# A change to a kernel

A Trainium2 kernel in raw Bass. Each change is traced through the code before it is run; then its result is given, and at the end why.

## The inputs

From the reference program:

~~~python
kernel_name = 'mk_decoder_preln_d2_seqx_r4_310a38'
~~~

The reference program's inputs, by name, type and shape:

~~~text
x: float32 [2, 1024, 256]
ctx_1024: float32 [2, 154, 256]
mask_SxS2_bk0: bool [1024, 154]
L0_attn_norm_g: float32 [256]
L0_attn_norm_b: float32 [256]
L0_attn_qw: float32 [256, 256]
L0_attn_kw: float32 [256, 256]
L0_attn_vw: float32 [256, 256]
L0_attn_ow: float32 [256, 256]
L0_attn_ob: float32 [256]
L0_attn_ffn_norm_g: float32 [256]
L0_attn_ffn_norm_b: float32 [256]
L0_attn_w1: float32 [512, 256]
L0_attn_b1: float32 [512]
L0_attn_w2: float32 [256, 512]
L0_attn_b2: float32 [256]
L0_xattn_w_q: float32 [256, 256]
L0_xattn_w_k: float32 [256, 256]
L0_xattn_w_v: float32 [256, 256]
L0_xattn_w_o: float32 [256, 256]
L0_ffn_rhs: float32 [256, 256]
L1_attn_Wq: float32 [256, 256]
L1_attn_Wk: float32 [256, 256]
L1_attn_Wv: float32 [256, 512]
L1_attn_Wg: float32 [256, 512]
L1_attn_gk_w1: float32 [256, 16]
L1_attn_gk_w2: float32 [16, 256]
L1_attn_gk_b: float32 [256]
L1_attn_Wo: float32 [512, 256]
L1_attn_rms_w: float32 [128]
L1_xattn_wq: float32 [256, 256]
L1_xattn_wk: float32 [256, 256]
L1_xattn_wv: float32 [256, 256]
L1_xattn_wo: float32 [256, 256]
L1_ffn_w1: float32 [1024, 256]
L1_ffn_conv_w: float32 [1024, 1, 3]
L1_ffn_conv_b: float32 [1024]
L1_ffn_w2: float32 [256, 1024]
~~~

## The kernel

This version passes the check below. Parts that the changes do not touch are left out, as marked.

~~~python
from contextlib import ExitStack
import math
import numpy as np
import concourse.bass as bass
from concourse import mybir
F32 = mybir.dt.float32
BF16 = mybir.dt.bfloat16
U8 = mybir.dt.uint8
ALU = mybir.AluOpType
ACT = mybir.ActivationFunctionType
AXX = mybir.AxisListType.X
P = 128
B, T, D = 2, 1024, 256
N = B * T
NT = N // P
BLK = 512
NB = N // BLK
SUB = BLK // P
KD = D // P
H, DH = 16, 16
NP = H // 2
# ... lines 22 to 36 left out
ONE = 1
def gammas():
    g = np.exp(np.linspace(math.log(1 / 32), math.log(1 / 512), H).astype(np.float32)).astype(np.float32)
# ... lines 40 to 92 left out
    def link(self, ins):
        self.n += 1
        ins.then_inc(self.sem, 1)
        self.eng.wait_ge(self.sem, self.off + (self.base + self.n) + ONE)
# ... lines 97 to 113 left out
def tokens(i, s=0, n=1, width=D):
    return bass.ds(i * (SUB * width) + s * width, n * width)
def normalise(nc, R, dve, i, xn, last_sem):
    for s in range(SUB):
        ins = nc.vector.tensor_scalar(
            xn[:, s * D:(s + 1) * D], R.x[:, tokens(i, s)],
            R.mv[:, bass.ds(i * (2 * SUB) + 2 * s, 1)], R.rstd[:, bass.ds(i * SUB + s, 1)],
# ... lines 121 to 130 left out
def block_stats(nc, R, chain, carrier, i):
# ... lines 132 to 139 left out
    chain.link(nc.vector.tensor_scalar(R.mv[:, bass.ds(i * (2 * SUB), 2 * SUB)], R.st_mv[:, :], 1.0, None, ALU.mult))
def rstd_stage(nc, R, name, loaded=False):
    R.sem.next_stage()
    with ExitStack() as ctx:
        var_ready = R.sem(f"{name}_var_ready")
        own = R.sem(f"{name}_own")
        rstd_done = R.sem(f"{name}_rstd_done")
        block = ctx.enter_context(nc.Block())
        @block.vector
        def _(dve):
            if loaded:
                dve.wait_ge(R.s_w, R.all_w)
                dve.wait_ge(R.s_r, R.all_r)
                dve.wait_ge(R.s_c, FIRST_DMAS)
            nc.vector.tensor_scalar(R.rv[:, :], R.mv[:, :].rearrange("p (t c) -> p t c", c=2)[:, :, 1],
                                    EPS, None, ALU.add).then_inc(own, 1)
            dve.wait_ge(own, 1 + ONE)
            nc.vector.reciprocal(R.rv[:, :], R.rv[:, :]).then_inc(var_ready, 1)
        @block.scalar
        def _(act):
            act.wait_ge(var_ready, 1 + ONE)
            nc.scalar.activation(R.rstd[:, :], R.rv[:, :], ACT.Sqrt).then_inc(rstd_done, 1)
def load_stage(nc, R, A):
    R.sem.next_stage()
    with ExitStack() as ctx:
        own = R.sem("load_own")
        shift_rows = ctx.enter_context(nc.sbuf_tensor("shift_rows", [16, 4 * PAIR], F32))
        carrier = R.sem("load_carrier")
        block = ctx.enter_context(nc.Block())
        @block.gpsimd
        def _(pool):
            pool.wait_ge(R.s_c, FIRST_DMAS)
            nc.gpsimd.tensor_copy(R.ident_b[:, :], R.t["ident"][:, :])
            nc.gpsimd.tensor_copy(R.shift_rows[0:16, :], shift_rows[:, :])
        @block.sync
        def _(sp):
            for b in range(B):
                sp.dma_start(R.x[:, b * (NT // B) * D:(b + 1) * (NT // B) * D].rearrange("p (t d) -> p t d", d=D),
                             A["x"][b, :, :].rearrange("(t p) d -> p t d", p=P)).then_inc(R.s_x[b], 16)
# ... lines 179 to 184 stand in the diff
            for b in range(B):
                dve.wait_ge(R.s_x[b], 16)
                with dve.Fori(0, NB // B) as i:
# ... lines 188 to 197 stand in the diff
        def sem(n):
            return (R.sem(f"{name}_{n}"))
        def sb(n, w):
            return ctx.enter_context(nc.sbuf_tensor(f"{name}_{n}", [P, w], F32))
        own, moments_ready, groups_ready, var_ready, rstd_ready = (
            sem(n) for n in ("own", "moments_ready", "groups_ready", "var_ready", "rstd_ready"))
        cmv, gin, gm, tmp, gr = sb("cmv", 8), sb("gin", 8), sb("gm", 8), sb("tmp", 4), sb("gr", 4)
        ps = ctx.enter_context(nc.psum_tensor(f"{name}_ps", [P, 512], F32))
        block = ctx.enter_context(nc.Block())
        v = lambda t: t[:, :].rearrange("p (q c) -> p q c", c=2)
        @block.vector
        def _(dve):
            chain = Chain(dve, own)
            chain.begin(0, 15)
            for q in range(4):
                chain.link(nc.vector.bn_aggr(cmv[:, 2 * q:2 * q + 2], R.cst[:, 12 * q:12 * q + 12]))
            chain.link(nc.vector.tensor_tensor(v(gin)[:, :, 1], v(cmv)[:, :, 0], v(cmv)[:, :, 0], ALU.mult))
            chain.link(nc.vector.tensor_tensor(v(gin)[:, :, 1], v(gin)[:, :, 1], v(cmv)[:, :, 1], ALU.add))
            nc.vector.tensor_copy(v(gin)[:, :, 0], v(cmv)[:, :, 0]).then_inc(moments_ready, 1)
            dve.wait_ge(groups_ready, 1 + ONE)
            chain.link(nc.vector.tensor_copy(gm[:, :], ps[:, 0:8]))
            chain.link(nc.vector.tensor_tensor(tmp[:, :], v(gm)[:, :, 0], v(gm)[:, :, 0], ALU.mult))
            chain.link(nc.vector.tensor_tensor(tmp[:, :], v(gm)[:, :, 1], tmp[:, :], ALU.subtract))
            chain.link(nc.vector.tensor_scalar(tmp[:, :], tmp[:, :], EPS, None, ALU.add))
            nc.vector.reciprocal(tmp[:, :], tmp[:, :]).then_inc(var_ready, 1)
            dve.wait_ge(rstd_ready, 1 + ONE)
            for k in range(KD):
                chain.link(nc.vector.tensor_scalar(gr[:, 2 * k:2 * k + 2], gr[:, 2 * k:2 * k + 2],
                                                   gn[:, k:k + 1], None, ALU.mult))
            chain.link(nc.vector.tensor_tensor(tmp[:, :], v(gm)[:, :, 0], gr[:, :], ALU.mult))
            wide = lambda t: t.unsqueeze(2).to_broadcast([P, 4, 2])
            chain.link(nc.vector.tensor_copy(R.g_scale[:, :].rearrange("p (q c) -> p q c", c=2), wide(gr[:, :])))
            for k in range(KD):
                ins = nc.vector.tensor_scalar(
                    R.g_shift[:, 4 * k:4 * k + 4].rearrange("p (q c) -> p q c", c=2),
                    tmp[:, 2 * k:2 * k + 2].unsqueeze(2).to_broadcast([P, 2, 2]), -1.0, gn[:, 2 + k:3 + k],
                    ALU.mult, ALU.add)
            chain.link(ins)
        @block.tensor
        def _(pe):
            pe.wait_ge(moments_ready, 1 + ONE)
            nc.tensor.matmul(ps[:, 0:8], R.t["group_mean"][:, :], gin[:, :], start=True, stop=True).then_inc(groups_ready, 1)
        @block.scalar
        def _(act):
            act.wait_ge(var_ready, 1 + ONE)
            nc.scalar.activation(gr[:, :], tmp[:, :], ACT.Sqrt).then_inc(rstd_ready, 1)
def to_channels_stage(nc, R, A):
    R.sem.next_stage()
    with ExitStack() as ctx:
        def sem(n):
            return (R.sem(f"ch_{n}"))
        xn_ready, y_saved, turned, xt_saved, own, carrier = (sem(n) for n in ("xn_ready", "y_saved", "turned", "xt_saved", "own", "carrier"))
        xn = ctx.enter_context(nc.sbuf_tensor("ch_xn", [P, SUB * D], F32))
        ps = ctx.enter_context(nc.psum_tensor("ch_ps", [P, 2, 512], F32))
# ... lines 252 to 258 stand in the diff
                dve.wait_ge(turned, i * 2 + ONE)
                dve.wait_ge(y_saved, i + ONE)
                normalise(nc, R, dve, i, xn, xn_ready)
            def channel_stats(i):
                dve.wait_ge(xt_saved, i * 2 + 2 + ONE)
                carried(dve, carrier)
                for k in range(KD):
                    ins = nc.vector.bn_stats(R.cst[:, bass.ds(i * 6 + k * 24, 6)], R.xt[:, bass.ds(i * BLK + k * N, BLK)])
                ins.then_inc(own, 1)
            normal(0)
            with dve.Fori(0, NB - 1) as i:
                normal(i + 1)
                channel_stats(i)
            channel_stats(NB - 1)
        @block.gpsimd
        def _(pool):
            pool.wait_ge(R.s_c, FIRST_DMAS)
            with pool.Fori(0, NB) as i:
                pool.wait_ge(xn_ready, i + 1 + ONE)
                nc.gpsimd.tensor_tensor(
                    R.y[:, tokens(i, 0, SUB)].rearrange("p (s d) -> p s d", d=D),
                    xn[:, :].rearrange("p (s d) -> p s d", d=D),
                    R.t["ob"][:, :].unsqueeze(1).to_broadcast([P, SUB, D]), ALU.add).then_inc(y_saved, 1)
        @block.tensor
        def _(pe):
            pe.wait_ge(R.s_c, FIRST_DMAS)
            with pe.Fori(0, NB) as i:
                pe.wait_ge(xn_ready, i + 1 + ONE)
                for k in range(KD):
                    pe.wait_ge(xt_saved, i * 2 + ONE)
                    for s in range(SUB):
                        ins = nc.tensor.transpose(ps[:, k, s * P:(s + 1) * P], xn[:, s * D + k * P:s * D + (k + 1) * P], R.t["ident"][:, :])
                    ins.then_inc(turned, 1)
        @block.scalar
        def _(act):
            with act.Fori(0, NB) as i:
                for k in range(KD):
                    act.wait_ge(turned, i * 2 + k + 1 + ONE)
                    nc.scalar.activation(R.xt[:, bass.ds(i * BLK + k * N, BLK)], ps[:, k, :], ACT.Copy).then_inc(xt_saved, 1)
RET_HEAD = "X J R K0".split()
RET_CHUNKS = "S0 O0 K1 A0 S1 Y0 O1 K2 T0 A1 S2 Y1 O2 K3 T1 A2 S3 Y2 O3 T2 A3".split()
RET_TURN = "X J Y3 T3 R K0 B".split()
RET_TAIL = "Y3 T3 B".split()
def retention_stage(nc, R):
    R.sem.next_stage()
    with ExitStack() as ctx:
        def sem(n):
            return (R.sem(f"ret_{n}"))
        def sb(n, w):
            return ctx.enter_context(nc.sbuf_tensor(f"ret_{n}", [P, w], F32))
        (xg_ready, q_ready, qk_ready, q_saved, k_saved, qd_ready, qn_ready, qroot_ready, kv_ready, ktok_saved, kroot_ready, v_ready,
         s_ready, a_ready, o_ready, o_saved, su_ready, state_ready, y_ready, y_made, yt_ready, yt_saved, y_kept, upd_own, own, rk_own, rq_own, carrier) = (
            sem(n) for n in "xg_ready q_ready qk_ready q_saved k_saved qd_ready qn_ready qroot_ready kv_ready ktok_saved kroot_ready v_ready "
            "s_ready a_ready o_ready o_saved su_ready state_ready y_ready y_made yt_ready yt_saved y_kept upd_own own rk_own rq_own carrier".split())
# ... lines 313 to 326 left out
        def schedule(eng):
            for st in RET_HEAD:
                yield st[0], 0, 0, 0
            with eng.Fori(0, NB - 1) as i:
                for st in RET_CHUNKS + RET_TURN:
                    s = int(st[1:] or 0)
                    ii = i + 1 if st in ("X", "J", "R", "K0") else i
                    yield st[0], s, ii, ii * SUB + s
            for st in RET_CHUNKS + RET_TAIL:
                s = int(st[1:] or 0)
                yield st[0], s, NB - 1, (NB - 1) * SUB + s
        @block.vector
        def _(dve):
            dve.wait_ge(R.s_r, R.all_r)
# ... lines 341 to 343 left out
            for st, s, i, c in schedule(dve):
                b = s % 2
                if st == "X":
                    dve.wait_ge(kv_ready, i * SUB + ONE)
                    for k in range(KD):
                        ins = nc.vector.tensor_scalar(
                            xg[:, k * BLK:(k + 1) * BLK], R.xt[:, bass.ds(i * BLK + k * N, BLK)],
                            R.g_scale[:, bass.ds(i + k * 4, 1)], R.g_shift[:, bass.ds(i + k * 4, 1)], ALU.mult, ALU.add)
                    ins.then_inc(xg_ready, 1)
                    dve.wait_ge(state_ready, i * (SUB + 1) + ONE)
                    nc.vector.tensor_scalar(state[:, :], state[:, :], W["keep"][:, bass.ds(i, 1)], None, ALU.mult).then_inc(state_ready, 1)
# ... lines 355 to 360 left out
                elif st == "R":
# ... lines 362 to 365 left out
                    nc.vector.reciprocal(rq[:, :], rq[:, :]).then_inc(rq_own, 1)
                elif st == "K":
# ... lines 368 to 371 left out
                    nc.vector.reciprocal(rk[:, :], rk[:, :]).then_inc(rk_own, 1)
# ... lines 373 to 404 left out
                elif st == "B":
                    dve.wait_ge(yt_saved, i * SUB + SUB + ONE)
                    carried(dve, carrier)
                    for k in range(KD):
                        ins = nc.vector.bn_stats(R.cst[:, bass.ds(i * 6 + k * 24, 6)], R.xt[:, bass.ds(i * BLK + k * N, BLK)])
                    ins.then_inc(own, 1)
        @block.gpsimd
        def _(pool):
            pool.wait_ge(R.s_r, R.all_r)
# ... lines 414 to 426 left out
        def _(pe):
            pe.wait_ge(R.s_r, R.all_r)
            for st, s, i, c in schedule(pe):
                b = s % 2
                if st == "J":
                    pe.wait_ge(xg_ready, i + 1 + ONE)
# ... lines 433 to 480 left out
                elif st == "A":
# ... lines 482 to 496 left out
                    pe.wait_ge(yt_saved, c + ONE)
                    for kk in range(KD):
                        ins = nc.tensor.matmul(ps[:, Y, 0:D], ot[:, kk * P:(kk + 1) * P], W["ow"][:, kk * D:(kk + 1) * D],
                                               start=(kk == 0), stop=(kk == KD - 1))
                    ins.then_inc(y_ready, 1)
                elif st == "T":
                    pe.wait_ge(y_made, c + 1 + ONE)
                    for k in range(KD):
                        ins = nc.tensor.transpose(ps[:, Y, k * P:(k + 1) * P], ynew[:, k * P:(k + 1) * P], W["ident"][:, :])
                    ins.then_inc(yt_ready, 1)
        @block.scalar
        def _(act):
            for st, s, i, c in schedule(act):
                if st == "J":
                    act.wait_ge(s_ready, i * SUB + ONE)
                    act.wait_ge(qd_ready, i + ONE)
                    act.wait_ge(q_ready, i + 1 + ONE)
                    nc.scalar.activation(qt[:, :].rearrange("p (k n) -> p k n", k=KD), ps[:, 0:2, :], ACT.Copy)
                    nc.scalar.activation(qsq[:, :].rearrange("p (k n) -> p k n", k=KD), ps[:, 0:2, :], ACT.Square).then_inc(q_saved, 1)
                elif st == "R":
                    act.wait_ge(qn_ready, i + 1 + ONE)
                    act.wait_ge(rq_own, 2 * i + ONE)
                    nc.scalar.activation(qroot[:, :], ps[:, Y, 0:SUB], ACT.Sqrt).then_inc(qroot_ready, 1)
                elif st == "K":
                    act.wait_ge(kv_ready, c + 1 + ONE)
                    act.wait_ge(su_ready, c + ONE)
                    act.wait_ge(v_ready, c + ONE)
                    nc.scalar.activation(ktok[:, :], ps[:, KV, 0:D], ACT.Copy)
                    nc.scalar.activation(ksq[:, :], ps[:, KV, 0:D], ACT.Square, accum_out=kn2[:, 0:1]).then_inc(ktok_saved, 1)
                    act.wait_ge(ktok_saved, c + 1 + ONE)
                    nc.scalar.activation(kroot[:, :], kn2[:, :], ACT.Sqrt).then_inc(kroot_ready, 1)
                elif st == "A":
                    act.wait_ge(o_ready, c + 1 + ONE)
                    act.wait_ge(y_ready, c + ONE)
                    nc.scalar.activation(ot[:, :], ps[:, O, 0:D], ACT.Copy).then_inc(o_saved, 1)
                elif st == "T":
                    act.wait_ge(yt_ready, c + 1 + ONE)
# ... lines 534 to 540 stand in the diff
        def sem(n):
            return (R.sem(f"ffn_{n}"))
        def sb(n, w):
            return ctx.enter_context(nc.sbuf_tensor(f"ffn_{n}", [P, w], F32))
        xg_ready, h_ready, act_ready, out_ready, xy_added, x_done, own, carrier = (
            sem(n) for n in "xg_ready h_ready act_ready out_ready xy_added x_done own carrier".split())
        HB = BLK // 2
        xg, hs = ([sb(f"{n}{h}", w) for h in range(2)] for n, w in (("xg", KD * HB), ("hs", 4 * HB)))
        ps = ctx.enter_context(nc.psum_tensor("ffn_ps", [P, 8, 512], F32))
        OUT = 4
        W = R.t
# ... lines 552 to 561 stand in the diff
        @block.vector
# ... lines 563 to 576 stand in the diff
                    if h == 1:
                        dve.wait_ge(x_done, i * 2 + 2 + ONE)
                        chain.begin(i, 3)
                        block_stats(nc, R, chain, carrier, i)
# ... lines 581 to 587 stand in the diff
        def _(pe):
            for st, h, i, n in schedule(pe):
                if st == "H":
                    pe.wait_ge(xg_ready, n + 1 + ONE)
                    for m in range(4):
                        if m == 0:
                            pe.wait_ge(act_ready, before(n) + ONE)
                        for k in range(KD):
# ... lines 596 to 602 stand in the diff
                        for m in range(4):
                            ins = nc.tensor.matmul(ps[:, OUT + h, s * D:(s + 1) * D], hs[h][:, m * HB + s * P:m * HB + (s + 1) * P],
                                                   W["w2"][:, m * D:(m + 1) * D], start=(m == 0), stop=(m == 3))
                    ins.then_inc(out_ready, 1)
        @block.scalar
        def _(act):
            for st, h, i, n in schedule(act):
                if st == "H":
                    act.wait_ge(h_ready, n + 1 + ONE)
                    act.wait_ge(out_ready, before(n) + ONE)
                    for m in range(4):
                        ins = nc.scalar.activation(hs[h][:, m * HB:(m + 1) * HB], ps[:, 2 * h + m // 2, (m % 2) * HB:(m % 2 + 1) * HB],
                                                   ACT.Silu, bias=W["b1"][:, m:m + 1])
                    ins.then_inc(act_ready, 1)
ROW0 = (0, MT[0], MT[0] + MT[1])
PROLOGUE = "X Q M0 M1 M2 M3 M4 M5 M6 M7 P".split()
UNITS = ("T0 T1 Q N0 T2 N1 M0 T3 N2 M1 T4 N3 M2 T5 M3 O W0 T6 M4 T7 M5 T8 M6 T9 M7 W1 T10 T11 F P W2".split(),
         "X T0 T1 N0 T2 N1 Q T3 N2 M0 T4 N3 M1 T5 M2 W0 T6 M3 T7 M4 T8 M5 T9 M6 W1 T10 M7 T11 F P W2".split())
EPILOGUE = "N0 N1 N2 N3 O".split()
def xattn_stage(nc, R, layer):
    zero_mask = layer == 0
    L = f"xa{layer}_"
    R.sem.next_stage()
    with ExitStack() as ctx:
        def sem(n):
            return (R.sem(L + n))
        def sb(n, w, dt=F32):
            return ctx.enter_context(nc.sbuf_tensor(L + n, [P, w], dt))
        (xn_ready, turned, xt_saved, c_copied, q_ready, q_saved, k_ready, k_saved, v_ready, v_saved,
         sc_ready, sc_copied, zero_found, sc_made, max_made, parts_ready, mt_ready, mt_saved, s_ready, nz_ready, t_ready,
         e_ready, w_ready, od_ready, o_saved, out_ready, x_done, mask_ready, mask_own, parts_own, o_own, tail_own,
         carrier, pool_carrier) = (
            sem(n) for n in "xn_ready turned xt_saved c_copied q_ready q_saved k_ready k_saved v_ready v_saved "
            "sc_ready sc_copied zero_found sc_made max_made parts_ready mt_ready mt_saved s_ready nz_ready t_ready "
            "e_ready w_ready od_ready o_saved out_ready x_done mask_ready mask_own parts_own o_own tail_own "
            "carrier pool_carrier".split())
        xn, xt, cs = sb("xn", SUB * D), sb("xt", KD * BLK), sb("cs", KD * PAIR)
# ... lines 640 to 657 left out
        def schedule(eng):
            def unit(i, kk, first=False, last=False):
                for st in UNITS[kk]:
                    letter, n = st[0], int(st[1:] or 0)
                    if letter in "XQMP":
                        ii, half = i + kk, 1 - kk
                        if last:
                            continue
                    elif letter in "NO":
                        ii, half = i - 1 + kk, 1 - kk
                        if first:
                            continue
                    else:
                        ii, half = i, kk
                    yield letter, n, ii, half, ii * 2 + half
            for st in PROLOGUE:
                yield st[0], int(st[1:] or 0), 0, 0, 0
            yield from unit(0, 0, first=True)
            with eng.Fori(0, NB - 1) as i:
                yield from unit(i, 1)
                yield from unit(i + 1, 0)
            yield from unit(NB - 1, 1, last=True)
            for st in EPILOGUE:
                yield st[0], int(st[1:] or 0), NB - 1, 1, NB * 2 - 1
        @block.vector
        def _(dve):
# ... lines 684 to 693 left out
            for st, n, i, kk, u in schedule(dve):
# ... lines 695 to 747 left out
                elif st == "N":
# ... lines 749 to 757 left out
                    quotients.link(nc.vector.reciprocal(rd[:, c], src))
                    nc.vector.tensor_tensor(ot[:, kk * BLK + n * P:kk * BLK + (n + 1) * P], ps[:, OD, c], rd[:, c], ALU.mult).then_inc(o_saved, 1)
                elif st == "O":
# ... lines 761 to 765 left out
                    dve.sem_inc(x_done, 1)
                    block_stats(nc, R, tail, carrier, i)
        @block.gpsimd
        def _(pool):
            for st, n, i, kk, u in schedule(pool):
                if st == "X":
                    pool.wait_ge(v_ready, i * 2 + ONE)
                    nc.gpsimd.tensor_copy(cs[:, :], W["ctx"][:, bass.ds(i * (KD * PAIR), KD * PAIR)]).then_inc(c_copied, 1)
                    if not zero_mask:
                        pool.wait_ge(mask_ready, i + ONE)
                        nc.gpsimd.tensor_copy(mf[:, :], W["mask"][:, bass.ds(i * (SUB * CTX), SUB * CTX)]).then_inc(mask_own, 1)
# ... lines 777 to 780 left out
                        nc.gpsimd.tensor_copy(
                            mb[:, bass.ds(i * (SUB * PAIR), SUB * PAIR)].rearrange("p (s a k) -> p s a k", s=SUB, a=2),
# ... lines 783 to 787 left out
        def _(pe):
            for st, n, i, kk, u in schedule(pe):
# ... lines 790 to 819 left out
                elif st == "M":
# ... lines 821 to 828 left out
                    for g in range(2):
                        ins = nc.tensor.matmul(ps[:, 5 + g, 0:PAIR], qt[kk][:, s * P:(s + 1) * P], kb[kk][:, (pr + g) * PAIR:(pr + g + 1) * PAIR],
                                               start=True, stop=zero_mask)
                        if not zero_mask:
                            ins = nc.tensor.matmul(ps[:, 5 + g, 0:PAIR], R.ident_b[:, :], mb[:, bass.ds(i * (SUB * PAIR) + s * PAIR, PAIR)],
# ... lines 834 to 840 left out
                elif st == "T":
# ... lines 842 to 849 left out
                    else:
                        for s in range(SUB):
                            nc.tensor.matmul(ps[0:MT[j], n % 3, s * P:(s + 1) * P],
                                             mb[:, bass.ds(i * (SUB * PAIR) + s * PAIR + ROW0[j], MT[j])], R.ident_b[:, :],
# ... lines 854 to 857 left out
                elif st == "W":
                    pe.wait_ge(weights_ready, u * 12 + 4 * n + 4 + ONE)
                    if n == 0:
                        pe.wait_ge(o_saved, u * 4 + ONE)
                        if kk == 0:
                            pe.wait_ge(x_done, i + ONE)
# ... lines 864 to 904 left out
def int8_stage(nc, R):
    R.sem.next_stage()
    with ExitStack() as ctx:
        def sem(n):
            return (R.sem(f"i8_{n}"))
        def sb(n, w, dt=F32):
            return ctx.enter_context(nc.sbuf_tensor(f"i8_{n}", [P, w], dt))
        (rs_ready, rs_row_ready, wq_ready, xq_ready, turned, xt_saved, out_ready, x_done, own, round_own, tail_own, carrier) = (
            sem(n) for n in "rs_ready rs_row_ready wq_ready xq_ready turned xt_saved out_ready x_done own round_own tail_own carrier".split())
        wmax, wrow, wf, wq = sb("wmax", KD), sb("wrow", D), sb("wf", KD * D), sb("wq", KD * D, BF16)
        winv = sb("winv", D)
        xn, am, ri, ls = sb("xn", SUB * D), sb("am", SUB), sb("ri", SUB), sb("ls", NT)
        xq, xt, sc = sb("xq", SUB * D, BF16), sb("xt", KD * BLK, BF16), sb("sc", SUB * D)
        ps = ctx.enter_context(nc.psum_tensor("i8_ps", [P, 8, 512], F32))
        W = R.t
        block = ctx.enter_context(nc.Block())
        xtp = [ps[:, k, 0:256].bitcast(BF16) for k in range(KD)]
        @block.vector
        def _(dve):
            chain = Chain(dve, own)
            chain.begin(0, 9)
            chain.link(nc.vector.tensor_reduce(wmax[:, :], W["rhs_t"][:, :].rearrange("p (k n) -> p k n", k=KD), AXX, ALU.max,
                                               apply_absolute_value=True))
            chain.link(nc.vector.tensor_scalar(wmax[:, :], wmax[:, :], 1e-12, 1.0 / 127.0, ALU.max, ALU.mult))
            dve.sem_inc(rs_ready, 1)
            dve.wait_ge(rs_row_ready, 1 + ONE)
            chain.link(nc.vector.tensor_copy(wrow[:, :], ps[:, 2, 0:D]))
            chain.link(nc.vector.reciprocal(winv[:, :], wrow[:, :]))
            chain.link(nc.vector.tensor_tensor(wf[:, :].rearrange("p (k n) -> p k n", k=KD), W["rhs"][:, :].rearrange("p (k n) -> p k n", k=KD),
                                               winv[:, :].unsqueeze(1).to_broadcast([P, KD, D]), ALU.mult))
            chain.link(nc.vector.tensor_scalar(wf[:, :], wf[:, :], MAGIC, MAGIC, ALU.add, ALU.subtract))
            chain.link(nc.vector.tensor_scalar(wf[:, :], wf[:, :], 127.0, -127.0, ALU.min, ALU.max))
            chain.link(nc.vector.tensor_copy(wq[:, :], wf[:, :]))
            dve.sem_inc(wq_ready, 1)
            chain.link(nc.vector.memset(am[:, :], 0.0))
            chain.end()
            rounding, tail = Chain(dve, round_own), Chain(dve, tail_own)
            def rounded(i):
                rounding.begin(i, 5)
                dve.wait_ge(xq_ready, i + ONE)
                for s in range(SUB):
                    ins = nc.vector.tensor_scalar(
                        xn[:, s * D:(s + 1) * D], R.x[:, tokens(i, s)],
                        R.mv[:, bass.ds(i * (2 * SUB) + 2 * s, 1)], R.rstd[:, bass.ds(i * SUB + s, 1)], ALU.subtract, ALU.mult)
# ... lines 949 to 956 stand in the diff
                rounding.link(ins)
                nc.vector.tensor_scalar(xq[:, :], xn[:, :], -MAGIC, None, ALU.add).then_inc(xq_ready, 1)
            def scaled(i):
                tail.begin(i, 5)
                dve.wait_ge(out_ready, i + 1 + ONE)
                for s in range(SUB):
                    ins = nc.vector.scalar_tensor_tensor(sc[:, s * D:(s + 1) * D], ps[:, 4 + s, 0:D], ls[:, bass.ds(i * SUB + s, 1)],
                                                         wrow[:, :], ALU.mult, ALU.mult)
                tail.link(ins)
                dve.sem_inc(x_done, 1)
                tail.link(nc.vector.tensor_tensor(R.x[:, tokens(i, 0, SUB)], sc[:, :], R.x[:, tokens(i, 0, SUB)], ALU.add))
                block_stats(nc, R, tail, carrier, i)
            rounded(0)
            with dve.Fori(0, NB - 1) as i:
                rounded(i + 1)
                scaled(i)
            scaled(NB - 1)
        @block.tensor
        def _(pe):
            pe.wait_ge(rs_ready, 1 + ONE)
            for k in range(KD):
                ins = nc.tensor.matmul(ps[:, 2, k * P:(k + 1) * P], wmax[:, k:k + 1].to_broadcast([P, P]), W["ident"][:, :], start=True, stop=True)
            ins.then_inc(rs_row_ready, 1)
            def turns(i):
                pe.wait_ge(xq_ready, i + 1 + ONE)
                pe.wait_ge(xt_saved, i + ONE)
                for k in range(KD):
                    for s in range(SUB):
                        ins = nc.tensor.transpose(xtp[k][:, s * P:(s + 1) * P], xq[:, s * D + k * P:s * D + (k + 1) * P], R.ident_b[:, :])
                ins.then_inc(turned, 1)
            def products(i):
                pe.wait_ge(xt_saved, i + 1 + ONE)
                pe.wait_ge(x_done, i + ONE)
                for s in range(SUB):
                    for k in range(KD):
                        ins = nc.tensor.matmul(ps[:, 4 + s, 0:D], xt[:, k * BLK + s * P:k * BLK + (s + 1) * P], wq[:, k * D:(k + 1) * D],
                                               start=(k == 0), stop=(k == KD - 1))
# ... lines 994 to 1006 left out
GLA_HEAD = "X 1 Q L K g N G P0 P1".split()
GLA_CHUNKS = "M0 P2 M1 P3 M2 M3".split()
GLA_TURN = "X 1 Q L K g N G t0 P0 w0 t1 P1 w1 S".split()
GLA_TAIL = "N t0 w0 t1 w1 S".split()
def gla_stage(nc, R):
    R.sem.next_stage()
    with ExitStack() as ctx:
        def sem(n):
            return (R.sem(f"gla_{n}"))
        def sb(n, w, dt=F32):
            return ctx.enter_context(nc.sbuf_tensor(f"gla_{n}", [P, w], dt))
        (xn_ready, turned, xt_saved, q_mm, q_saved, k_mm, k_saved, g1_mm, g1_saved, gl_mm, z_ready, zneg_ready,
         e_ready, l_ready, g_ready, gate_mm, gate_e, gate_ready, sums_mm, c_ready, eq_ready, q1_ready, kt_mm,
         es_ready, kd_ready, v_mm, v_saved, scores_mm, a_ready, sst_ready, su_mm, state_done, o_mm, og_ready, sq_ready,
         log_ready, rr_ready, on_ready, ot_mm, ot_saved, out_mm, x_done, own, carrier) = (
# ... lines 1022 to 1024 left out
            "log_ready rr_ready on_ready ot_mm ot_saved out_mm x_done own carrier".split())
# ... lines 1026 to 1035 left out
        def schedule(eng):
            for st in GLA_HEAD:
                s = int(st[1:] or 0)
                yield st[0], s, 0, s
            with eng.Fori(0, NB - 1) as i:
                for st in GLA_CHUNKS + GLA_TURN:
                    s = int(st[1:] or 0)
                    ii = i + 1 if st[0] in "X1QLKgNG" or st in ("P0", "P1") else i
                    yield st[0], s, ii, ii * SUB + s
            i = NB - 1
            for st in GLA_CHUNKS + GLA_TAIL:
                s = int(st[1:] or 0)
                yield st[0], s, i + (st == "N"), i * SUB + s
# ... lines 1049 to 1053 left out
        def _(dve):
# ... lines 1055 to 1060 left out
            for st, s, i, c in schedule(dve):
# ... lines 1062 to 1093 left out
                elif st == "M":
                    dve.wait_ge(state_done, c + i + ONE)
                    if s == 0:
                        nc.vector.tensor_scalar(state[:, :], state[:, :], W["keep"][:, bass.ds(i, 1)], None, ALU.mult).then_inc(state_done, 1)
# ... lines 1098 to 1124 left out
                elif st == "w":
                    dve.wait_ge(out_mm, i * 2 + s + 1 + ONE)
                    nc.vector.tensor_tensor(R.x[:, tokens(i, 2 * s, 2)], ps[:, 3, :], R.x[:, tokens(i, 2 * s, 2)], ALU.add).then_inc(x_done, 1)
                elif st == "S":
                    dve.wait_ge(x_done, i * 2 + 2 + ONE)
# ... lines 1130 to 1138 left out
        def _(pe):
            def project(bank, w, xs, signal):
# ... lines 1141 to 1144 left out
                ins.then_inc(signal, 1)
            for st, s, i, c in schedule(pe):
# ... lines 1147 to 1231 left out
                elif st == "w":
                    pe.wait_ge(ot_saved, i * 2 + s + 1 + ONE)
                    pe.wait_ge(x_done, i * 2 + s + ONE)
# ... lines 1235 to 1240 left out
        def _(act):
            for st, s, i, c in schedule(act):
# ... lines 1243 to 1272 left out
                elif st == "G":
# ... lines 1274 to 1308 left out
BN_STEPS = "h0 h1 H0 h2 H1 h3 H2 h4 H3 h5 H4 h6 H5 h7 H6 H7 R0 R1 Q0 R2 Q1 V0 R3 Q2 V1 Q3 V2 V3".split()
def bitnet_stage(nc, R):
    R.sem.next_stage()
    with ExitStack() as ctx:
        def sem(n):
            return (R.sem(f"bn_{n}"))
        def sb(n, w, dt=F32):
            return ctx.enter_context(nc.sbuf_tensor(f"bn_{n}", [P, w], dt))
        (sums_own, sums_ready, mean_ready, inv_ready, xn_own, xq_ready, turned, xt_saved, sr_ready, own, h_mm, hs_ready, t0_ready,
         tap_ready, conv_ready, f_ready, tr_mm, r_own, r_ready, q_ready, qt_mm, qt_saved, out_mm, x_done) = (
            sem(n) for n in "sums_own sums_ready mean_ready inv_ready xn_own xq_ready turned xt_saved sr_ready own h_mm hs_ready t0_ready "
            "tap_ready conv_ready f_ready tr_mm r_own r_ready q_ready qt_mm qt_saved out_mm x_done".split())
# ... lines 1321 to 1326 left out
        with ExitStack() as ctx1:
            def sb1(n, w, dt=F32):
                return ctx1.enter_context(nc.sbuf_tensor(f"bn_{n}", [P, w], dt))
            junk = sb1("junk", KD * FH)
            xn, xq, am, sc, ri = sb1("xn", SUB * D), sb1("xq", SUB * D, BF16), sb1("am", SUB), sb1("sc", SUB), sb1("ri", SUB)
# ... lines 1332 to 1338 left out
            with nc.Block() as block:
                @block.vector
                def _(dve):
                    chain = Chain(dve, xn_own)
                    with dve.Fori(0, NB) as i:
                        chain.begin(i, 5)
                        dve.wait_ge(xq_ready, i + ONE)
                        for s in range(SUB):
                            ins = nc.vector.tensor_scalar(
                                xn[:, s * D:(s + 1) * D], R.x[:, tokens(i, s)],
                                R.mv[:, bass.ds(i * (2 * SUB) + 2 * s, 1)], R.rstd[:, bass.ds(i * SUB + s, 1)], ALU.subtract, ALU.mult)
                        chain.link(ins)
                        chain.link(nc.vector.tensor_reduce(am[:, :], xn[:, :].rearrange("p (s d) -> p s d", d=D), AXX, ALU.max,
# ... lines 1352 to 1354 left out
                        chain.link(nc.vector.tensor_scalar(sc[:, :], am[:, :], 1e-5, 1.0 / 127.0, ALU.max, ALU.mult))
                        chain.link(nc.vector.reciprocal(ri[:, :], sc[:, :]))
                        for s in range(SUB):
                            ins = nc.vector.tensor_scalar(xn[:, s * D:(s + 1) * D], xn[:, s * D:(s + 1) * D], ri[:, s:s + 1], MAGIC, ALU.mult, ALU.add)
# ... lines 1359 to 1367 left out
                    nc.vector.reciprocal(winv[:, :], wm[:, :]).then_inc(inv_ready, 1)
# ... lines 1369 to 1388 left out
                def _(act):
# ... lines 1390 to 1392 left out
                    with act.Fori(0, NB) as i:
                        act.wait_ge(turned, i + 1 + ONE)
                        for k in range(KD):
                            nc.scalar.activation(xq_t[:, bass.ds(i * BLK + k * HX + 1, BLK)], ps[:, k, 0:256].bitcast(BF16), ACT.Copy)
                        act.wait_ge(sr_ready, i + 1 + ONE)
                        nc.scalar.activation(srow[:, bass.ds(i * BLK + 1, BLK)], ps[:, 2, :], ACT.Copy).then_inc(xt_saved, 1)
# ... lines 1399 to 1403 left out
        with nc.Block() as block:
            def schedule(eng):
                with eng.Fori(0, NB) as i:
                    for st in BN_STEPS:
                        n, per = int(st[1]), NC if st[0] in "hH" else SUB
                        yield st[0], n, i, i * per + n, i * per + max(n - 1, 0)
            @block.vector
            def _(dve):
                for st, c, i, n, used in schedule(dve):
                    b = c % 2
                    if st == "h":
                        dve.wait_ge(h_mm, n + 1 + ONE)
                        dve.wait_ge(conv_ready, used + ONE)
                        nc.vector.tensor_tensor(hs[b][:, 1:BLK + 1], ps[:, b, :], srow[:, bass.ds(i * BLK + 1, BLK)], ALU.mult)
                        for e in range(2):
                            ins = nc.vector.scalar_tensor_tensor(
                                hs[b][:, e * (BLK + 1):e * (BLK + 1) + 1], ps[:, HALO + b, e:e + 1], W["halo_keep"][:, bass.ds(i * 2 + e, 1)],
                                srow[:, bass.ds(i * BLK + e * (BLK + 1), 1)], ALU.mult, ALU.mult)
                        ins.then_inc(hs_ready, 1)
                    elif st == "H":
# ... lines 1424 to 1432 left out
                    elif st == "R":
# ... lines 1434 to 1437 left out
                        dve.wait_ge(x_done, i * SUB + ONE)
# ... lines 1439 to 1441 left out
                        nc.vector.reciprocal(ri2[:, c:c + 1], sc2[:, c:c + 1]).then_inc(r_own, 1)
# ... lines 1443 to 1450 left out
                    elif st == "V":
                        dve.wait_ge(out_mm, n + 1 + ONE)
                        nc.vector.scalar_tensor_tensor(R.x[:, tokens(i, c)], ps[:, OUT, 0:D], os[:, c:c + 1], R.x[:, tokens(i, c)],
                                                       ALU.mult, ALU.add).then_inc(x_done, 1)
            @block.tensor
            def _(pe):
                for st, c, i, n, used in schedule(pe):
                    b = c % 2
                    if st == "h":
# ... lines 1460 to 1462 left out
                        for k in range(KD):
                            nc.tensor.matmul(ps[:, b, :], w1q[:, k * FH + c * P:k * FH + (c + 1) * P], xq_t[:, bass.ds(i * BLK + k * HX + 1, BLK)],
                                             start=(k == 0), stop=(k == KD - 1))
                        for e in range(2):
                            for k in range(KD):
                                ins = nc.tensor.matmul(ps[:, HALO + b, e:e + 1], w1q[:, k * FH + c * P:k * FH + (c + 1) * P],
                                                       xq_t[:, bass.ds(i * BLK + k * HX + e * (BLK + 1), 1)], start=(k == 0), stop=(k == KD - 1))
# ... lines 1470 to 1485 left out
                    elif st == "V":
                        pe.wait_ge(qt_saved, n + 1 + ONE)
                        pe.wait_ge(x_done, n + ONE)
# ... lines 1489 to 1492 left out
            def _(act):
                for st, c, i, n, used in schedule(act):
# ... lines 1495 to 1497 left out
                        act.wait_ge(conv_ready, used + ONE)
                        nc.scalar.activation(t0[b][:, :], hs[b][:, 0:BLK], ACT.Identity, scale=W["conv_w"][:, 3 * c:3 * c + 1],
                                             bias=W["conv_b"][:, c:c + 1]).then_inc(t0_ready, 1)
                    elif st == "H":
                        act.wait_ge(conv_ready, n + 1 + ONE)
                        nc.scalar.activation(f[:, c * BLK:(c + 1) * BLK], f[:, c * BLK:(c + 1) * BLK], ACT.Silu).then_inc(f_ready, 1)
                    elif st == "Q":
                        act.wait_ge(qt_mm, n + 1 + ONE)
                        act.wait_ge(out_mm, used + ONE)
                        nc.scalar.activation(hqt[b][:, :], ps[:, QT, :].bitcast(BF16), ACT.Copy).then_inc(qt_saved, 1)
def store_stage(nc, R, out):
    R.sem.next_stage()
    with ExitStack() as ctx:
        stored = R.sem("stored")
        block = ctx.enter_context(nc.Block())
        @block.sync
        def _(sp):
            sp.dma_start(out.rearrange("b (t p) d -> p (b t) d", p=P),
                         R.x[:, :].rearrange("p (t d) -> p t d", d=D)).then_inc(stored, 16)
            sp.wait_ge(stored, 16 + ONE)
def program(nc, A, out, stages=99, only=None):
    R = Space()
    with ExitStack() as ctx:
        def sb(n, w, dt=F32):
            return ctx.enter_context(nc.sbuf_tensor(n, [P, w], dt))
        R.x, R.mv, R.rv, R.rstd = sb("x_res", NT * D), sb("mv", 2 * NT), sb("rv", NT), sb("rstd", NT)
        R.st, R.st_mv = sb("st", 6 * SUB), sb("st_mv", 2 * SUB)
        R.order = [n for n in A if n not in ("x", "shift_rows")]
        R.t = {n: sb(f"w_{n}", A[n].shape[1], A[n].dtype) for n in R.order}
        R.eps = R.t["eps"]
        R.ident_b, R.shift_rows = sb("ident_b", P, BF16), sb("shift_rows_b", 4 * PAIR, BF16)
        R.sem = Semaphores(nc)
        R.s_x = [ctx.enter_context(nc.semaphore(f"x{b}_loaded")) for b in range(B)]
        R.s_c, R.s_r, R.s_w = (ctx.enter_context(nc.semaphore(n)) for n in ("first_loaded", "layer0_loaded", "weights_loaded"))
        R.second = [n for n in R.order if n in SECOND]
        R.third = [n for n in R.order if n not in FIRST and n not in SECOND]
        R.all_r, R.all_w = 16 * len(R.second), 16 * len(R.third)
# ... lines 1535 to 1541 stand in the diff
            with ExitStack() as ctx2:
                def sb2(n, w, dt=F32):
                    return ctx2.enter_context(nc.sbuf_tensor(n, [P, w], dt))
                R.y, R.xt, R.cst = sb2("y_res", NT * D), sb2("xt", KD * N), sb2("cst", 48)
                R.g_scale, R.g_shift = sb2("g_scale", 8), sb2("g_shift", 8)
                to_channels_stage(nc, R, A)
                affine_stage(nc, R, "gn1", R.t["gn1"])
                retention_stage(nc, R)
                affine_stage(nc, R, "gn2", R.t["gn2"])
                ffn_stage(nc, R)
        later = (lambda: xattn_stage(nc, R, 0), lambda: int8_stage(nc, R), lambda: gla_stage(nc, R),
                 lambda: xattn_stage(nc, R, 1), lambda: bitnet_stage(nc, R))
        for n, stage in enumerate(later, 1):
            if wanted(n):
                if n != only:
                    rstd_stage(nc, R, f"ln{n}", n == 1)
                stage()
        store_stage(nc, R, out)
def rows(w):
    k = max(w.shape[0] // P, 1)
    return np.ascontiguousarray(w.reshape(k, -1, w.shape[1]).transpose(1, 0, 2).reshape(-1, k * w.shape[1]))
def cols(v):
    return np.ascontiguousarray(v.reshape(-1, P).T)
def bcast(v):
    return np.ascontiguousarray(np.broadcast_to(v[None, :], (P, v.shape[0])))
def layout(inp):
    n = {k: np.asarray(v) for k, v in inp.items()}
    f32 = constants()
    a = {"x": n["x"]}
    a["ident"], a["group_mean"] = f32.pop("ident"), f32.pop("group_mean")
    a["ob"] = bcast(n["L0_attn_ob"])
    a["gn1"] = np.concatenate([cols(n["L0_attn_norm_g"]), cols(n["L0_attn_norm_b"])], 1)
    a["gn2"] = np.concatenate([cols(n["L0_attn_ffn_norm_g"]), cols(n["L0_attn_ffn_norm_b"])], 1)
    a["qw"], a["kw"] = rows(n["L0_attn_qw"].T), rows(n["L0_attn_kw"].T)
    a["kvw"] = rows(np.concatenate([n["L0_attn_kw"].T, n["L0_attn_vw"].T], 1))
    a["ow"] = rows(n["L0_attn_ow"].T)
    a["b2"] = bcast(n["L0_attn_b2"])
    a["w1"], a["b1"], a["w2"] = rows(n["L0_attn_w1"].T), cols(n["L0_attn_b1"]), rows(n["L0_attn_w2"].T)
# ... lines 1580 to 1599 left out
def kernel(**inputs):
# ... lines 1601 to 1604 left out
    aps = {n: nc.dram_tensor(f"in_{n}", a.shape, mybir.dt.from_np(a.dtype), kind="ExternalInput").ap() for n, a in arrays.items()}
# ... lines 1606 to 1609 left out
~~~

## The check

Each version is built for the chip and then run in the instruction-level simulator with its race detector on. The run must end, and the outputs must be finite and agree with the reference within bounds. A version can fail by a data race, a semaphore race, a deadlock, NaN or inf, wrong values, a read of memory that it has not written, or a refusal by the build. The simulator fills memory that was never written with NaN and refuses most reads of bytes that still belong to an earlier tile.

## Change 1, to the kernel above

~~~diff
--- before.py
+++ after.py
@@ -179,6 +179,7 @@
             sp.dma_start(shift_rows[:, :], A["shift_rows"]).then_inc(R.s_c, 16)
             for n in FIRST[1:]:
                 sp.dma_start(R.t[n][:, :], A[n]).then_inc(R.s_c, 16)
+            load_named(R, A, sp, R.second, R.s_r)
         @block.vector
         def _(dve):
             chain = Chain(dve, own)
@@ -188,10 +189,9 @@
                     chain.begin(i, 3)
                     block_stats(nc, R, chain, carrier, i + b * (NB // B))
                     chain.end(NB // B)
-def load_rest(nc, R, A, sp):
-    for names, signal in ((R.second, R.s_r), (R.third, R.s_w)):
-        for n in names:
-            sp.dma_start(R.t[n][0:A[n].shape[0], :], A[n]).then_inc(signal, 16)
+def load_named(R, A, sp, names, signal):
+    for n in names:
+        sp.dma_start(R.t[n][0:A[n].shape[0], :], A[n]).then_inc(signal, 16)
 def affine_stage(nc, R, name, gn):
     R.sem.next_stage()
     with ExitStack() as ctx:
@@ -252,7 +252,7 @@
         block = ctx.enter_context(nc.Block())
         @block.sync
         def _(sp):
-            load_rest(nc, R, A, sp)
+            load_named(R, A, sp, R.third, R.s_w)
         @block.vector
         def _(dve):
             def normal(i):
@@ -534,7 +534,7 @@
                     for k in range(KD):
                         ins = nc.scalar.activation(R.xt[:, bass.ds(i * BLK + k * N + s * P, P)], ps[:, Y, k * P:(k + 1) * P], ACT.Copy)
                     ins.then_inc(yt_saved, 1)
-FFN_STEPS = "H1 V0 H0 V1".split()
+FFN_STEPS = "H1 G0 V0 H0 G1 V1".split()
 def ffn_stage(nc, R):
     R.sem.next_stage()
     with ExitStack() as ctx:
@@ -552,10 +552,11 @@
         block = ctx.enter_context(nc.Block())
         before = lambda n: max(n - 1, 0) if isinstance(n, int) else n - 1
         def schedule(eng):
-            yield "H", 0, 0, 0
+            for st in ("G0", "H0", "G1"):
+                yield st[0], int(st[1]), 0, int(st[1])
             with eng.Fori(0, NB - 1) as i:
                 for st in FFN_STEPS:
-                    h, ii = int(st[1]), i + 1 if st == "H0" else i
+                    h, ii = int(st[1]), i + 1 if st in ("G0", "H0", "G1") else i
                     yield st[0], h, ii, ii * 2 + h
             for st in ("H1", "V0", "V1"):
                 yield st[0], int(st[1]), NB - 1, (NB - 1) * 2 + int(st[1])
@@ -563,14 +564,14 @@
         def _(dve):
             chain = Chain(dve, own)
             for st, h, i, n in schedule(dve):
-                if st == "H":
+                if st == "G":
                     dve.wait_ge(h_ready, before(n) + ONE)
                     for k in range(KD):
                         ins = nc.vector.tensor_scalar(
                             xg[h][:, k * HB:(k + 1) * HB], R.xt[:, bass.ds(i * BLK + k * N + h * HB, HB)],
                             R.g_scale[:, bass.ds(i + k * 4, 1)], R.g_shift[:, bass.ds(i + k * 4, 1)], ALU.mult, ALU.add)
                     ins.then_inc(xg_ready, 1)
-                else:
+                elif st == "V":
                     dve.wait_ge(out_ready, n + 1 + ONE)
                     dve.wait_ge(xy_added, i + 1 + ONE)
                     nc.vector.tensor_tensor(R.x[:, tokens(i, 2 * h, 2)], ps[:, OUT + h, :], R.x[:, tokens(i, 2 * h, 2)], ALU.add).then_inc(x_done, 1)
@@ -581,7 +582,7 @@
         @block.gpsimd
         def _(pool):
             with pool.Fori(0, NB) as i:
-                pool.wait_ge(xg_ready, i * 2 + 1 + ONE)
+                pool.wait_ge(x_done, i * 2 + ONE)
                 nc.gpsimd.tensor_tensor(R.x[:, tokens(i, 0, SUB)], R.x[:, tokens(i, 0, SUB)], R.y[:, tokens(i, 0, SUB)],
                                         ALU.add).then_inc(xy_added, 1)
         @block.tensor
@@ -596,7 +597,7 @@
                             ins = nc.tensor.matmul(ps[:, 2 * h + m // 2, (m % 2) * HB:(m % 2 + 1) * HB], W["w1"][:, k * F1 + m * P:k * F1 + (m + 1) * P],
                                                    xg[h][:, k * HB:(k + 1) * HB], start=(k == 0), stop=(k == KD - 1))
                     ins.then_inc(h_ready, 1)
-                else:
+                elif st == "V":
                     pe.wait_ge(act_ready, n + 1 + ONE)
                     pe.wait_ge(x_done, before(n) + ONE)
                     for s in range(2):
@@ -949,8 +950,9 @@
                 rounding.link(ins)
                 rounding.link(nc.vector.tensor_reduce(am[:, :], xn[:, :].rearrange("p (s d) -> p s d", d=D), AXX, ALU.max,
                                                       apply_absolute_value=True))
-                rounding.link(nc.vector.tensor_scalar(ls[:, bass.ds(i * SUB, SUB)], am[:, :], 1e-12, 1.0 / 127.0, ALU.max, ALU.mult))
-                rounding.link(nc.vector.reciprocal(ri[:, :], ls[:, bass.ds(i * SUB, SUB)]))
+                nc.vector.tensor_scalar(ls[:, bass.ds(i * SUB, SUB)], am[:, :], 1e-12, 1.0 / 127.0, ALU.max, ALU.mult)
+                rounding.link(nc.vector.tensor_scalar(ri[:, :], am[:, :], 1e-12, 1.0 / 127.0, ALU.max, ALU.mult))
+                rounding.link(nc.vector.reciprocal(ri[:, :], ri[:, :]))
                 dve.wait_ge(turned, i + ONE)
                 for s in range(SUB):
                     ins = nc.vector.tensor_scalar(xn[:, s * D:(s + 1) * D], xn[:, s * D:(s + 1) * D], ri[:, s:s + 1], MAGIC, ALU.mult, ALU.add)
@@ -1535,7 +1537,7 @@
         load_stage(nc, R, A)
         alone = only is not None and only > 0
         if alone:
-            load_rest(nc, R, A, nc.sync)
+            load_named(R, A, nc.sync, R.third, R.s_w)
         rstd_stage(nc, R, "ln0", alone)
         wanted = lambda n: n == only if only is not None else n < stages
         if wanted(0):
~~~

### Trace

1. The hunks, in order.
 - `load_stage` SP: adds `load_named(R, A, sp, R.second, R.s_r)`; touches the `R.t` tiles of the second group and `R.s_r`.
 - `load_rest` becomes `load_named`, one group per call.
 - `to_channels_stage` SP: loads only `R.third` on `R.s_w`.
 - `FFN_STEPS` gains `G0`, `G1`; the FFN schedule has a new head and new index rule.
 - FFN vector: the `xg` work moves from `H` to `G`; `else` becomes `elif st == "V"`.
 - FFN gpsimd: the wait changes from `xg_ready` to `x_done`.
 - FFN tensor: `else` becomes `elif st == "V"`.
 - int8: `ls` is written unlinked; `ri` is computed from `am`, then inverted in place.
 - `program`: the `alone` path loads only the third group.

2. The loads. Does each weight still arrive once? `R.second` goes out in `load_stage`, which `program` always calls; `R.third` goes out in `to_channels_stage`, or in the `alone` branch. The totals `R.all_r, R.all_w = 16 * len(R.second), 16 * len(R.third)` match one increment of 16 per tensor. Retention waits for the whole sum, `dve.wait_ge(R.s_r, R.all_r)`, with the same on pool and PE. The Trainium skill, on DMA, says that several transfers sharing a semaphore are only proven by the full count; the full count is what is awaited.

3. Do these earlier DMAs hit bytes in use? Their destinations are the `w_...` tiles, allocated in `program` before any stage and never released until its end. The temporary in `load_stage` is `shift_rows`, whose DMA increments `R.s_c`, and pool waits `FIRST_DMAS` before copying it. `R.s_c` gets no new increments. The second group still in flight when the block ends writes only persistent tiles. `load_named` is a module-level name, resolved at call time, and its arguments match at all three call sites.

4. The FFN order, with NB = 4. Head: G0(0) n=0, H0(0) n=0, G1(0) n=1. Loop i=0..2: H1(i) n=2i+1, G0(i+1) n=2i+2, V0(i) n=2i, H0(i+1) n=2i+2, G1(i+1) n=2i+3, V1(i) n=2i+1. Tail: H1, V0, V1 of block 3, n=7, 6, 7. Each of n=0..7 appears once for G, H and V. G runs 0,1,2,...,7 in order on the vector engine, so `xg_ready` counts in the order that `pe.wait_ge(xg_ready, n + 1 + ONE)` assumes.

5. Can G overwrite an `xg[h]` that PE is still reading? G(n) reuses the tile of n-2 and waits `h_ready` at `before(n) + ONE`, n-1 increments. n=0 and n=1 need none, being first uses. n=2 needs 1, H(0) done; n=3 needs 2, H(1) done; n=5 needs 4; n=7 needs 6, H(5) done. The wait matches the reuse exactly.

6. Is there a cycle? Take i=0. PE runs H0(0) after G0, then H1(0) after G1(0), both in the vector head with no blocking wait. Vector G0(1) wants `h_ready` 1, given by H0(0). Vector V0(0) wants `out_ready` 1 and `xy_added` 1. PE V0(0) follows H1(0), and wants `act_ready` 1 and `x_done` at -1+ONE, already met. Then G1(1) wants `h_ready` 2, from H1(0). PE H0(1) wants `xg_ready` 3, from G0(1), which precedes V0(0) on vector. PE V1(0) wants `act_ready` 2 and `x_done` 1, from V0(0).
 Trip i=2: G0(3) wants 5, from H0(2); G1(3) wants 6, from H1(2); the tail H1(3) wants `xg_ready` 8, from G1(3). ScalarE waits `out_ready` at n-1: H0(i+1) wants 2i+1, from V0(i), which PE issues before H0(i+1). All close.

7. PSUM in the new order. H uses banks 0-3, two per half, and V uses `OUT + h`, 4 and 5. PE rewrites H banks after `act_ready` n-1, meaning ScalarE finished n-2; V banks after `x_done` n-1. Vector reads only 4 and 5 here, ScalarE only 0-3. `hs[h]` is rewritten after `out_ready` n-1, so V(n-2) has finished. No collision on bank or tile remains.

8. Pool now waits `x_done` at `i * 2 + ONE`. Block 0 starts at once; block 1 wants 2; block 3 wants 6. Does pool wait on something that waits on it? V0(i) needs `xy_added` i+1, while pool's add for block i needs V0 and V1 of block i-1 only. Those came earlier on vector, so there is no cycle.
 Is the write of `R.x` ordered? Vector V(i) waits `xy_added` i+1 before touching block i; `block_stats` of i reads the columns of block i while pool may write block i+1, `tokens(i, 0, SUB)` being disjoint.

9. For block 0, the removed `xg_ready` wait might have ordered pool behind earlier writers of `R.x` and `R.y`. Those writers lie in earlier blocks; the whole affine "gn2" `nc.Block()` stands between retention and FFN. The kernel elsewhere crosses this boundary with no wait of its own: `to_channels_stage` normalises from `R.rstd`, written by ScalarE in `rstd_stage`, and `store_stage` reads `R.x` unwaited. So the old wait likely carried no extra order anyway.

10. Unhandled letters: ScalarE has only `if st == "H"`, PE has `H` and `elif` V, so `G` emits nothing there. The statistics sit inside the V branch with `h == 1`, once per block, keeping `chain.begin(i, 3)` in step.

11. int8 link count: `rounding.begin(i, 5)`. After: `xn`, `tensor_reduce`, `ri` scale, reciprocal, magic add: five. Before: also five. The chain offsets stay right.

12. The unlinked `ls` write: who reads it? `scaled(i)`, through `ls[:, bass.ds(i * SUB + s, 1)]`. Between lie at least three later links on the same engine, the first on the `tensor_scalar` immediately behind it. The skill's Vector page warns that a back-to-back read-after-write is stale without a semaphore, but one intervening op or a semaphore removes that; here there are both. Unlinked members before a linked last are also how `normalise`-style loops pass `xn` onward: only the last `ins` is linked, and the next reduction reads all of `xn`.

13. `ri`: the scale reads `am` after the linked reduction, the reciprocal reads `ri` after its link, and the magic add follows the reciprocal's link. The previous trip's readers of `ri` were covered by `rounding.link(ins)`. The value 1/(max(am,1e-12)/127) is the same expression as before. `ri` is `[P, SUB]` and `am` the same width, in SBUF, fp32: legal.

14. The omitted bodies of `Semaphores` and `Chain` are not changed by the diff. No fault emerged. The riskiest new access is pool's early add into `R.x`, closed by `dve.wait_ge(xy_added, i + 1 + ONE)` and by the disjoint block columns; next the `xg` reuse, closed by `h_ready` at `before(n)`. The forecast is that the version passes.

Verdict before the run: it passes the check (chance of passing: 93 in 100).

### Result

The version passed the check.

## Why change 1 passed

A near version failed with a semaphore race:

~~~text
SemaphoreRace: DVE (I-9470) waits for semaphore $158 ffn_xy_added >= 2, which can be met by SP (I-2027) (incremented it to 1), Pool (I-2198) (incremented it to 2) and also by Pool (I-2198) (incremented it to 2), Pool (I-2198) (incremented it to 3): on hardware the wait may pass after either.
~~~

From that version to this one:

~~~diff
--- before.py
+++ after.py
@@ -583,5 +583,5 @@
         def _(pool):
             with pool.Fori(0, NB) as i:
-                pool.wait_ge(xg_ready, i * 2 + 1 + ONE)
+                pool.wait_ge(x_done, i * 2 + ONE)
                 nc.gpsimd.tensor_tensor(R.x[:, tokens(i, 0, SUB)], R.x[:, tokens(i, 0, SUB)], R.y[:, tokens(i, 0, SUB)],
                                         ALU.add).then_inc(xy_added, 1)
~~~

The fragile point is the vector wait `dve.wait_ge(xy_added, i + 1 + ONE)` in V0 of block i. After the change, `G0` of block i+1 runs before that wait.

The near version kept `pool.wait_ge(xg_ready, i * 2 + 1 + ONE)`. Block 1's add then needed three `xg_ready` counts, all given by G0(0), G1(0) and G0(1), before V0(0) waits. Pool could take `xy_added` from 2 to 3 while DVE still waited for >= 2. The message says this: the wait of DVE (I-9470) can be met by SP (I-2027) reaching 1 and Pool (I-2198) reaching 2, and also by Pool (I-2198) reaching 2 and then 3. The wait's block is not printed in the message; block 0 follows from the value 2 with ONE = 1.

With `pool.wait_ge(x_done, i * 2 + ONE)`, block 1's add needs both V0(0) and V1(0), which run after their own `xy_added` waits. Only one set of increments can meet each wait.

The kernel before the change had the same `xg_ready` line. There the `xg` work sat in `H`, and H0 of block i+1 followed V0 of block i, so the third count came after the wait had passed. The deciding rule is that an increment which a wait did not count must be ordered after the wait or after the increments that it counted.

On a chip. No chip run of this version is shown, and a pass in the simulator leaves that open.

The trace in hindsight. The forecast was right. Step 8 decided it: pool's add for block i needs V0 and V1 of block i-1. That fact also keeps the `xy_added` wait single-valued, but the step used it only against a cycle and for data order. It never asked whether two increments could meet the wait, nor compared with the old `xg_ready` wait under the new G order.

Step 6 is false in "wants `act_ready` 2 and `x_done` 1, from V0(0)". V1(0) has n=1, and `before(n)` gives 0, so the wait is `x_done` 0 + ONE, already met.

The result settles, in simulation, the doubt on the stage boundary in step 9 and the unlinked `ls` write in step 12. Step 14 notes the left-out `Semaphores` and `Chain` bodies without resting on them.

To carry over. When a producer step is moved ahead of a consumer's wait, check every other engine gated on that producer's semaphore: it may now run a trip ahead and give a second increment that meets a wait not yet passed, which races unless it is ordered after the increments that the wait counted.
